# Layer norm, rotary causal attention and capacity-limited top-6 mixture of experts

A Trainium2 kernel in raw Bass, and a series of changes to it. Each change is traced through the code, then its result is given.

A Python list, `SCHED`, names every stage once, and the engine queues printed here walk that list in order, each issuing its own part of a stage. Matrix products that pass through the shared PSUM banks are numbered by `ring_counts`; `ring_full`, `act_emptied` and `dve_emptied` hand each bank between the tensor engine and the scalar or vector engine that empties it. Tokens are routed to 64 experts in 16 groups of four, the sync queue writes the experts' rows to `y_rows`, and the pool queue gathers six rows per token into four `gb` buffers guarded by `gb_in` and `gb_used`. Each 128-token chunk of `acc` is completed by a `fin` stage and a `comb` stage. `acc_done` counts those stages, and the four `fsh` stages, in schedule order, and each `store` waits for the larger of the two counts of its chunk.

## The inputs

The reference program's inputs, by name, type and shape:

~~~text
L0_attn_x: float32 [4, 512, 256]
L0_attn_wq: float32 [256, 256]
L0_attn_wk: float32 [256, 256]
L0_attn_wv: float32 [256, 256]
L0_attn_wo: float32 [256, 256]
L0_ffn_gate_w: float32 [64, 256]
L0_ffn_w_gate: float32 [64, 256, 176]
L0_ffn_w_up: float32 [64, 256, 176]
L0_ffn_w_down: float32 [64, 176, 256]
L0_ffn_sw_gate: float32 [256, 352]
L0_ffn_sw_up: float32 [256, 352]
L0_ffn_sw_down: float32 [352, 256]
~~~

## The kernel

This version passes the check below. Parts that the changes do not touch are left out, as marked.

~~~python
from contextlib import ExitStack
import concourse.bass as bass
from concourse import mybir
ALU = mybir.AluOpType
ACT = mybir.ActivationFunctionType
AX = mybir.AxisListType
F32 = mybir.dt.float32
BF16 = mybir.dt.bfloat16
U32 = mybir.dt.uint32
P = 128
B, S, D = 4, 512, 256
T = B * S
NC = T // P
CB = S // P
H, DK = 16, 16
HB = P // DK
E, TOPK, CAP, I = 64, 6, 32, 176
IH = I // 2
IS = 2 * I
EG = P // CAP
NG = E // EG
NU = B * 2
NA = 2 * NU
NT = 6
KQ = NT * DK
KM = KQ + 3
EPS = 1e-5
BIG = 3.0e38
SM = [(0, 128), (128, 128), (256, 96)]
NDV = 2 + 3 * EG
C_ID, C_COS, C_SIN, C_BASE, C_OWN, C_PERM, C_TRI, C_M1, C_M2, C_IDS, C_END = (
    0, 128, 640, 1152, 1216, 1220, 1348, 1476, 1604, 1732, 1764)
def score_fills():
    first = [(qc, h, n) for qc, n in ((0, 4), (1, 2), (2, 1), (3, 1)) for h in range(0, 4, n)]
    second = [(kc, h, n) for kc, n in ((0, 1), (1, 1), (2, 2), (3, 4)) for h in range(0, 4, n)]
    return first, second
FIRST, SECOND = score_fills()
NF = len(FIRST)
PT_OFF = [0, 4 * 512, 4 * (512 + 384), 4 * (512 + 384 + 256)]
PT_W = 4 * (512 + 384 + 256 + 128)
MAX_Q = ((0, 1, 2), (3, 4, 5), (6, 7, 8), (9, 10))
EXP_Q = ((), (0, 1, 2), (3, 4, 5, 6), (7, 8, 9, 10))
def schedule():
    out = [("ln", 0)] + [("wT", i) for i in range(5)] + [("xT", c) for c in range(CB)] + [("ln", 1), ("proj", 0)]
    for c in range(CB, NC):
        out += [("xT", c), ("lg", c - CB)]
    out += [("lg", NC - CB + i) for i in range(CB)]
    out += [("route", 0), ("qk", 0), ("V", 0), ("weights", 0), ("sh", (0, 0)), ("pos", 0), ("pos", 1)]
    out += [("att", (0, 0)), ("att", (0, 1)), ("hot", 0), ("att", (0, 2)), ("att", (0, 3)), ("oh", 0),
            ("proj", 1), ("hot", 1), ("mT", 0), ("sh", (0, 1)),
            ("att", (1, 0)), ("att", (1, 1)), ("oh", 1), ("hot", 2), ("att", (1, 2)), ("att", (1, 3)), ("oh", 2), ("hot", 3),
            ("mT", 1), ("qk", 1), ("sh", (0, 2)), ("oh", 3), ("disp", 0), ("slots", 0), ("wperm", 0)]
    SUMS = [(12, 3)] + [(13, q) for q in range(4)] + [(14, 1), (14, 2), (14, 3)] + [(s, q) for s in (15, 16) for q in range(4)]
    PROJ_STEPS = (2, 4, 6, 7, 8, 9)
    for s in range(2, NA + 3):
        experts = []
        for g in (2 * (s - 3), 2 * (s - 3) + 1) if s >= 3 else ():
            experts.append([("xg", g), ("gu", g), ("aT", g), ("dn", g)] if g < NG else [])
        experts = experts or [[], []]
        fill = []
        if s in PROJ_STEPS:
            fill.append(("proj", 2 + PROJ_STEPS.index(s)))
        if s % 4 == 1 and s < NA:
            fill.append(("V", s // 4))
        if 6 < s < NA - 1 and s % 4 != 2:
            fill.append(("sh", ((s - 3) // 4, (s - 3) % 4)))
        if s in (NA - 1, NA):
            fill += [("sh", (B - 1, m)) for m in ((0, 1) if s == NA - 1 else (2,))]
        if 6 <= s < NA + 2 and s % 4 == 2:
            fill += [("fin", s - 6 + i) for i in range(CB)]
        if s < NA + 2:
            for q in range(4):
                out.append(("att", (s, q)))
                if s >= 4 and s % 2 == 0:
                    out.append(("norm", ((s - 4) // 2, q)))
                if s == NA + 1:
                    out += [("norm", (NU - 1, q)), ("fsh", NC - CB + q), ("fin", NC - CB + q)]
                if (s, q) in SUMS:
                    c = SUMS.index((s, q))
                    out += [("comb", c)] + [("gather", c + CB)] * (c + CB < NC)
                if s == 3 and q == 1:
                    out.append(("qk", 2))
                out += experts[0][q:q + 1]
                if q >= 3:
                    out += experts[1][:1]
                    experts[1] = experts[1][1:]
        unit = (s - 3) // 2 if s >= 3 and s % 2 == 1 else NU
        if unit < NU - 1:
            out.append(("take", unit))
        if s < NA:
            out += fill[:1] + [("mT", s)]
            fill = fill[1:]
        while experts[1] or fill:
            out += experts[1][:1] + fill[:1]
            experts[1], fill = experts[1][1:], fill[1:]
        if s % 2 == 0 and 4 <= s and s // 2 + 1 < NU:
            out.append(("qk", s // 2 + 1))
        if s == 11:
            out += [("gather", i) for i in range(CB)]
        if s in (13, 14, 16):
            out += [("store", CB * {13: 0, 14: 1, 16: 2}[s] + i) for i in range(CB)]
    out += [("store", c) for c in range(12, NC)]
    return out
SCHED = schedule()
RING = {"wT": (1, "act"), "xT": (1, "act"), "lg": (1, "act"), "pos": (1, "dve"), "wperm": (1, "act"),
        "proj": (2, "dve"), "V": (2, "act"), "mT": (1, "act"), "xg": (1, "act"), "gu": (1, "dve"),
        "aT": (1, "act"), "dn": (1, "act"), "sh": (2, "dve"), "fsh": (1, "dve"), "fin": (1, "dve")}
EARLY_BANKS = 5
def ring_counts():
    fill, emptied, banks, before, count, last = {}, [], [], [], {"act": 0, "dve": 0}, {}
    early = True
    for stage in SCHED:
        early = early and stage[0] != "att"
        if stage[0] in RING:
            fill[stage] = len(emptied)
            k, engine = RING[stage[0]]
            for _ in range(k):
                n = len(emptied)
                count[engine] += 1
                emptied.append((engine, count[engine]))
                banks.append(n % (EARLY_BANKS if early else 2))
                before.append(last.get(banks[n]))
                last[banks[n]] = n
    return fill, emptied, banks, before
FILL, EMPTIED, BANKS, BEFORE = ring_counts()
LAST_EARLY = FILL[("pos", 1)]
def program(nc, x, wq, wk, wv, wo, gate_w, w_gate, w_up, w_down, sw_gate, sw_up, sw_down, const, out):
    xn_rows = nc.dram_tensor("xn_rows", (T, D), F32, kind="Internal").ap()
    y_rows = nc.dram_tensor("y_rows", (1 + E * CAP, D), F32, kind="Internal").ap()
    parts_d = nc.dram_tensor("parts_d", (2, 2, 3, DK, HB, S), BF16, kind="Internal").ap()
    with ExitStack() as ctx:
        def sb(name, shape, dt=F32):
            return ctx.enter_context(nc.sbuf_tensor(name, shape, dt))
        def bank(name):
            return ctx.enter_context(nc.psum_tensor(name, [P, 512], F32))
        def sem(name):
            return ctx.enter_context(nc.semaphore(name))
        cst = sb("cst", [P, C_END])
        cstb = sb("cstb", [P, C_END - C_TRI], BF16)
        identb = sb("identb", [P, P], BF16)
        onesb = sb("onesb", [P, P], BF16)
        onehat = sb("onehat", [P, 2, 32])
        graw = sb("graw", [E, D])
        wT = sb("wT", [P, 4, 2, D])
        gT = sb("gT", [P, 2, E])
        swg = sb("swg", [P, 2, IS])
        swu = sb("swu", [P, 2, IS])
        swd = sb("swd", [P, 3, D])
        acc = sb("acc", [P, NC, D])
        xnT = sb("xnT", [P, 2, T])
        st6 = sb("st6", [P, B, CB, 6])
        mv = sb("mv", [P, B, CB, 2])
        vareps = sb("vareps", [P, B, CB])
        std = sb("std", [P, B, CB])
        rstd = sb("rstd", [P, B, CB])
        newton = sb("newton", [P, B, CB])
        def carver(region):
            at = [0]
            def carve(n, dt=F32):
                lo = at[0]
                at[0] += n if dt == F32 else n // 2
                return region[:, lo:at[0]] if dt == F32 else region[:, lo:at[0]].bitcast(dt)
            return carve
        probs = sb("probs", [P, PT_W])
        att_mem = sb("att_mem", [P, CB * H * 32 + 2 * S + 3 * S])
        carve = carver(att_mem)
        vhat = carve(CB * H * 32).rearrange("p (c h w) -> p c h w", c=CB, h=H)
        aT = carve(2 * S).rearrange("p (k t) -> p k t", k=2)
        hT = carve(3 * S).rearrange("p (m t) -> p m t", m=3)
        carve = carver(att_mem)
        xn = carve(NC * D).rearrange("p (c d) -> p c d", c=NC)
        wgu_mem = sb("wgu_mem", [P, 2 * 2 * EG * 2 * I])
        carve = carver(wgu_mem)
        L = carve(NC * (E + 2)).rearrange("p (c e) -> p c e", c=NC)
        key = L[:, :, 0:E]
        Lrep = carve(NC * (E + 2)).rearrange("p (c e) -> p c e", c=NC)
        valid = Lrep[:, :, 0:E]
        mask = carve(NC * E, BF16).rearrange("p (c e) -> p c e", c=NC)
        cum = carve(NC * E, BF16).rearrange("p (c e) -> p c e", c=NC)
        ex = carve(NC * E).rearrange("p (c e) -> p c e", c=NC)
        pos1 = carve(NC * E, BF16).rearrange("p (c e) -> p c e", c=NC)
        carve = carver(wgu_mem)
        wraw = carve(8 * D).rearrange("p (w o d) -> p w o d", w=4, o=2)
        top8 = sb("top8", [P, NC, 8])
# ... lines 185 to 224 left out
        NGB = 4
# ... lines 226 to 235 left out
        xn_out = sem("xn_out")
        const_b = sem("const_b"); rsum_ready = sem("rsum_ready"); pool_set = sem("pool_set");
        var_ready = sem("var_ready"); std_ready = sem("std_ready")
        xn_ready = sem("xn_ready")
# ... lines 240 to 262 left out
        def emptied(eng, stage, k=None):
            n = FILL[stage] + (RING[stage[0]][0] - 1 if k is None else k)
            engine, count = EMPTIED[n]
            eng.wait_ge(act_emptied if engine == "act" else dve_emptied, count)
        def filled(eng, stage, k=0):
            n = FILL[stage] + k
            eng.wait_ge(ring_full, n + 1)
            return ring[BANKS[n]]
        order = {}
        for kind, arg in SCHED:
            order[(kind, arg)] = sum(1 for k2, _ in order if k2 == kind)
        ident = cst[:, C_ID:C_ID + P]
        tri = cstb[:, 0:P]
        mask_qk = cstb[:, P:2 * P]
        mask_kq = cstb[:, 2 * P:3 * P]
        ids = cstb[:, 3 * P:3 * P + 2 * NC].rearrange("p (c t) -> p c t", t=2)
        cosT = cst[:, C_COS:C_COS + S]
        sinT = cst[:, C_SIN:C_SIN + S]
        x_v = x.rearrange("b (c p) d -> b p c d", p=P)
        xn_v = xn_rows.rearrange("(b c p) d -> b p c d", p=P, c=CB)
        out_v = out.rearrange("b (c p) d -> b c p d", p=P)
        def acc_count(c, kind):
            n = 0
            for k2, a2 in SCHED:
                if k2 in ("fin", "fsh", "comb"):
                    n += 1
                    if k2 == kind and a2 == c:
                        return n
        def split(engine, link, i):
            link(engine.tensor_add(rot1[:, i, :], rot1[:, i, :], rot2[:, i, :]))
            link(engine.tensor_copy(parts[:, i, 0, :], rot1[:, i, :]))
            link(engine.tensor_tensor(rot1[:, i, :], rot1[:, i, :], parts[:, i, 0, :], ALU.subtract))
            link(engine.tensor_copy(parts[:, i, 1, :], rot1[:, i, :]))
            engine.tensor_tensor(parts[:, i, 2, :], rot1[:, i, :], parts[:, i, 1, :], ALU.subtract
                                 ).then_inc(parts_ready, 1)
        def split_count(a):
            return 2 * (a + 1)
        block = ctx.enter_context(nc.Block())
        @block.sync
        def _(sp):
            sp.dma_start(acc[:, 0:CB, :], x_v[0]).then_inc(x_in[0], 16)
            sp.dma_start(cst[:, 0:C_COS], const[:, 0:C_COS]).then_inc(id_in, 16)
            for i, w in enumerate((wq, wk, wv, wo)):
                sp.dma_start(wraw[:, i, :, :], w.rearrange("(o p) d -> p o d", p=P)).then_inc(w_in, 16)
            sp.dma_start(graw[:, :], gate_w).then_inc(w_in, 16)
            sp.dma_start(cst[:, C_COS:C_END], const[:, C_COS:C_END]).then_inc(c_in, 16)
            for b in range(1, B):
                sp.dma_start(acc[:, CB * b:CB * b + CB, :], x_v[b]).then_inc(x_in[b], 16)
            sp.dma_start(swg[:, :, :], sw_gate.rearrange("(p k) i -> p k i", k=2)).then_inc(sw_in, 16)
            sp.dma_start(swu[:, :, :], sw_up.rearrange("(p k) i -> p k i", k=2)).then_inc(sw_in, 16)
            for m, (m0, mw) in enumerate(SM):
                sp.dma_start(swd[0:mw, m, :], sw_down[m0:m0 + mw, :]).then_inc(sw_in, 16)
            def load_experts(G):
                buf = G % 2
                if G >= 2:
                    emptied(sp, ("gu", G - 2))
                elif G == 0:
                    sp.wait_ge(slots_ready, 1)
                    sp.wait_ge(onehot_ready, 4)
                for i, w in enumerate((w_gate, w_up)):
                    sp.dma_start(wgu[:, buf, i, :, :, :].rearrange("p e k i -> p e (k i)"),
                                 w[EG * G:EG * G + EG].rearrange("e (p k) i -> p e (k i)", k=2)
                                 ).then_inc(wgu_in[buf], 16)
                if G >= 2:
                    emptied(sp, ("dn", G - 2))
                else:
                    sp.wait_ge(onehot_used, 4)
                sp.dma_start(wdn[0:IH, buf, :, :, :].rearrange("p e k d -> p e (k d)"),
                             w_down[EG * G:EG * G + EG].rearrange("e (p k) d -> p e (k d)", k=2)
                             ).then_inc(wdn_in[buf], 16)
            for kind, a in SCHED:
                if kind == "lg" and a == NC - 1:
                    for b in range(B):
                        sp.wait_ge(xn_ready, CB * (b + 1))
                        sp.dma_start(xn_v[b], xn[:, CB * b:CB * b + CB, :]).then_inc(xn_out, 16)
                elif kind == "slots":
                    load_experts(0)
                    load_experts(1)
                    sp.wait_ge(pool_set, 1)
                    sp.dma_start(y_rows[0:1, :], zrow[:, :]).then_inc(z_out, 16)
                elif kind == "proj":
                    buf = a % 2
                    sp.wait_ge(parts_ready, split_count(a))
                    if a >= 2:
                        sp.wait_ge(qk_in[buf], 9 * 16 * (a // 2))
                    for i in range(2):
                        for t in range(3):
                            sp.dma_start(parts_d[buf, i, t].rearrange("d h n -> h d n"),
                                         parts[:, i, t, :]).then_inc(parts_out, 16)
                elif kind == "qk":
                    buf = a % 2
                    sp.wait_ge(parts_out, 6 * 16 * (a + 1))
                    if a >= 2:
                        sp.wait_ge(sc_full, NF * (2 * a - 2))
                    for t, src in enumerate((0, 0, 0, 1, 1, 2)):
                        sp.dma_start(q6[DK * t:DK * t + DK, buf, :, :], parts_d[buf, 0, src]
                                     ).then_inc(qk_in[buf], 16)
                    for t0, n in ((0, 3), (3, 2), (5, 1)):
                        sp.dma_start(k6[DK * t0:DK * (t0 + n), buf, :, :],
                                     parts_d[buf, 1, 0:n].rearrange("t d h n -> (t d) h n")
                                     ).then_inc(qk_in[buf], 16)
                elif kind == "dn":
                    emptied(sp, ("dn", a))
                    sp.dma_start(y_rows[1 + P * a:1 + P * a + P, :], ys[:, a % 2, :]).then_inc(y_out[a % 2], 16)
                    if a + 2 < NG:
                        load_experts(a + 2)
                elif kind == "store":
                    sp.wait_ge(acc_done, max(acc_count(a, "fin"), acc_count(a, "comb")))
                    sp.dma_start(out_v[a // CB, a % CB], acc[:, a, :]).then_inc(out_done, 16)
            sp.wait_ge(out_done, 16 * NC)
        @block.gpsimd
        def _(pool):
            links = [0]
            def link(ins):
                links[0] += 1
                ins.then_inc(pool_chain, 1)
                pool.wait_ge(pool_chain, links[0])
            nc.gpsimd.memset(zrow[:, :], 0.0).then_inc(pool_set, 1)
            nc.gpsimd.memset(onesb[:, :], 1.0).then_inc(pool_set, 1)
            link(nc.gpsimd.memset(onehat[:, :, :], 0.0))
            for i in range(2):
                nc.gpsimd.memset(onehat[:, i, DK * i:DK * i + DK], 1.0).then_inc(pool_set, 1)
            emptied(pool, ("wT", 3))
            nc.gpsimd.memset(L[:, :, E:E + 2], BIG).then_inc(pool_set, 1)
            pool.wait_ge(pool_set, 5)
            nc.gpsimd.memset(k6[KQ:P, :, :, :], 1.0).then_inc(pool_set, 1)
            pool.wait_ge(pool_set, 6)
            nc.gpsimd.memset(cum[:, 0, :], 0.0).then_inc(pool_set, 1)
            def gather_tokens(G):
                if G >= 4:
                    emptied(pool, ("xg", G - 4))
                pool.indirect_dma_start(out=xg[:, G % 4, :], out_offset=None, in_=xn_rows,
                                        in_offset=bass.IndirectOffsetOnAxis(ap=toku[:, G:G + 1], axis=0)
                                        ).then_inc(xg_in[G % 4], 16)
            for kind, a in SCHED:
                if kind == "proj":
                    for i in range(1 if a == 0 else 2):
                        pool.wait_ge(rot_ready, 2 * a + i + 1)
                        if a >= 1 and i == 0:
                            pool.wait_ge(parts_out, 6 * 16 * a)
                        split(nc.gpsimd, link, i)
                elif kind == "weights":
                    pool.wait_ge(rsum_ready, 1)
                    rb = rsum[:, :].rearrange("p (c o) -> p c o", o=1).broadcast_to([P, NC, E])
                    link(nc.gpsimd.tensor_tensor(ex[:, :, :], ex[:, :, :], rb, ALU.mult))
                    exg = ex[:, :, :].rearrange("p c (g e) -> p (c g) e", e=EG)
                    dg = disp[:, :, :, :].rearrange("p c g n -> p (c g) n")
                    part = [dg[:, :, 2 + EG * t:2 + EG * t + EG] for t in range(3)]
                    link(nc.gpsimd.tensor_copy(part[0], exg))
                    link(nc.gpsimd.tensor_tensor(exg, exg, part[0], ALU.subtract))
                    link(nc.gpsimd.tensor_copy(part[1], exg))
                    link(nc.gpsimd.tensor_tensor(part[2], exg, part[1], ALU.subtract))
                    idb = ids.rearrange("p c (o t) -> p c o t", o=1).broadcast_to([P, NC, NG, 2])
                    pool.wait_ge(const_b, 2)
                    nc.gpsimd.tensor_copy(disp[:, :, :, 0:2], idb).then_inc(weights_ready, 1)
                elif kind == "disp":
                    pool.wait_ge(tok_ready, 1)
                    pool.wait_ge(onehot_used, 4)
                    for G in range(4):
                        gather_tokens(G)
                elif kind == "xT" and a == NC - 1:
                    pool.wait_ge(xn_out, 16 * B)
                    emptied(pool, (kind, a))
                    nc.gpsimd.memset(vhat[:, :, :, :], 0.0).then_inc(pool_set, 1)
                elif kind == "xg" and a + 4 < NG:
                    gather_tokens(a + 4)
                elif kind == "gather":
                    if a == 0:
                        pool.wait_ge(slots_ready, 1)
                        pool.wait_ge(z_out, 16)
                        for i in range(2):
                            pool.wait_ge(y_out[i], 16 * (NG // 2))
                    if a >= NGB:
                        pool.wait_ge(gb_used, a - NGB + 1)
                    for k in range(TOPK):
                        pool.indirect_dma_start(out=gb[a % NGB][:, k, :], out_offset=None, in_=y_rows,
                                                in_offset=bass.IndirectOffsetOnAxis(
                                                    ap=slotu[:, a, k:k + 1], axis=0)
                                                ).then_inc(gb_in[a % NGB], 16)
        @block.scalar
        def _(act):
            act.wait_ge(id_in, 16)
            nc.scalar.activation(identb[:, :], ident, ACT.Copy).then_inc(const_b, 1)
            tanhs = 0
            for kind, a in SCHED:
                if kind == "wT":
                    r = filled(act, (kind, a))
                    if a < 4:
                        nc.scalar.activation(wT[:, a, :, :].rearrange("p k d -> p (k d)"), r[:, :],
                                             ACT.Copy).then_inc(act_emptied, 1)
                    else:
                        nc.scalar.activation(gT[:, :, :].rearrange("p k e -> p (k e)"), r[:, 0:2 * E],
                                             ACT.Copy).then_inc(act_emptied, 1)
                elif kind == "xT":
                    if a == 0 or a == CB:
                        bs = slice(0, 1) if a == 0 else slice(1, B)
                        act.wait_ge(var_ready, bs.stop)
                        nc.scalar.activation(std[:, bs, :], vareps[:, bs, :], ACT.Sqrt).then_inc(std_ready, 1)
                    r = filled(act, (kind, a))
                    nc.scalar.activation(xnT[:, :, P * a:P * a + P],
                                         r[:, 0:2 * P].rearrange("p (k t) -> p k t", k=2),
                                         ACT.Copy).then_inc(act_emptied, 1)
                elif kind == "lg":
                    r = filled(act, (kind, a))
                    nc.scalar.activation(L[:, a, 0:E], r[:, 0:E], ACT.Copy).then_inc(act_emptied, 1)
                elif kind == "route":
                    act.wait_ge(c_in, 16)
                    nc.scalar.activation(cstb[:, :], cst[:, C_TRI:C_END], ACT.Copy).then_inc(const_b, 1)
                    act.wait_ge(negtop_ready, 1)
                    emptied(act, ("lg", NC - 1))
                    for c in range(NC):
                        nc.scalar.activation(ex[:, c, :], L[:, c, 0:E], ACT.Exp, bias=negtop[:, c:c + 1],
                                             accum_out=exsum[:, c:c + 1]).then_inc(ex_ready, 1)
                elif kind == "V":
                    if a == 0:
                        act.wait_ge(pool_set, 8)
                    else:
                        act.wait_ge(pv_done, CB * 4 * a)
                    for i in range(2):
                        r = filled(act, (kind, a), i)[:, :].rearrange("p (c h2 e d) -> p c h2 e d", c=2, e=2, d=DK)
                        vv = vhat[:, 2 * i:2 * i + 2, :, :].rearrange("p c (h2 e) w -> p c h2 e w", e=2)
                        for cc in range(2):
                            for e in range(2):
                                last = nc.scalar.activation(vv[:, cc, :, e, DK * e:DK * e + DK],
                                                            r[:, cc, :, e, :], ACT.Copy)
                        last.then_inc(act_emptied, 1)
                elif kind == "take":
                    b, blk = a // 2, a % 2
                    act.wait_ge(pv_done, CB * (2 * a + 2))
                    if b >= 1 and blk == 0:
                        emptied(act, ("fin", CB * b - 1))
                    if a >= 1:
                        act.wait_ge(norm_done, CB * a)
                    nc.scalar.activation(denom[:, :], pD[:, :], ACT.Copy)
                    nc.scalar.activation(aT[:, blk, :], pO[:, :], ACT.Copy).then_inc(taken, 1)
                elif kind == "mT":
                    if a >= 2:
                        act.wait_ge(m_in[a % 2], 48 * (a // 2))
                    r = filled(act, (kind, a))
                    nc.scalar.activation(mrow[:, a % 2, :], r[:, :].bitcast(BF16)[0:12, 0:S],
                                         ACT.Copy).then_inc(act_emptied, 1)
                    emptied(act, (kind, a))
                    for t in range(3):
                        act.dma_start(q6[KQ + t:KQ + t + 1, a // 2 % 2, a % 2::2, :],
                                      mrow[4 * t:4 * t + 4, a % 2, :]).then_inc(m_in[a % 2], 16)
                elif kind == "att" and 1 <= a[0] <= NA:
                    g = a[0] - 1
                    for i in EXP_Q[a[1]]:
                        kc, h0, n = SECOND[i]
                        act.wait_ge(sc_full, NF * g + i + 1)
                        if g >= 1:
                            act.wait_ge(pv_done, CB * (g - 1) + kc + 1)
                        w = S - P * kc
                        o = PT_OFF[kc] + h0 * w
                        nc.scalar.activation(probs[:, o:o + n * w], psc[(NF * g + i) % 2][:, 0:n * w],
                                             ACT.Exp, scale=DK ** -0.5).then_inc(exp_done, 1)
                elif kind == "xg":
                    r = filled(act, (kind, a))
                    if a >= 2:
                        emptied(act, ("gu", a - 2))
                    nc.scalar.activation(xgT[:, a % 2, :, :].rearrange("p k t -> p (k t)"), r[:, 0:2 * P],
                                         ACT.Copy).then_inc(act_emptied, 1)
                elif kind == "gu":
                    r = filled(act, (kind, a))
                    if a >= 1:
                        emptied(act, ("gu", a - 1))
                    nc.scalar.activation(th[:, :], r[:, 0:I], ACT.Tanh, scale=0.5).then_inc(tanh_ready, 1)
                elif kind == "aT":
                    r = filled(act, (kind, a))
# ... lines 532 to 553 left out
        def _(dve):
            links = [0]
            def link(ins):
                links[0] += 1
                ins.then_inc(dve_chain, 1)
                dve.wait_ge(dve_chain, links[0])
            def variances(b):
                dve.wait_ge(x_in[b], 16)
                for c in range(CB):
                    last = nc.vector.bn_stats(st6[:, b, c, :], acc[:, CB * b + c, :])
                link(last)
                for c in range(CB):
                    last = nc.vector.bn_aggr(mv[:, b, c, :], st6[:, b, c, :])
                link(last)
                nc.vector.tensor_scalar(vareps[:, b, :], mv[:, b, :, 1], EPS, None, ALU.add).then_inc(var_ready, 1)
            shs = 0
            for kind, a in SCHED:
# ... lines 571 to 584 left out
                elif kind == "route":
                    emptied(dve, ("lg", NC - 1))
                    dve.wait_ge(pool_set, 7)
                    for c in range(NC):
                        last = nc.vector.max(top8[:, c, :], L[:, c, :])
# ... lines 590 to 601 left out
                elif kind == "pos":
# ... lines 603 to 606 left out
                    cs = slice(8 * a, 8 * a + 8)
                    base = cst[:, C_BASE:C_BASE + E].rearrange("p (o e) -> p o e", o=1).broadcast_to([P, 8, E])
                    link(nc.vector.scalar_tensor_tensor(valid[:, cs, :], r, float(CAP), mask[:, cs, :],
                                                        ALU.is_lt, ALU.mult))
# ... lines 611 to 626 left out
                elif kind == "disp":
# ... lines 628 to 633 left out
                    link(nc.vector.tensor_tensor(w3[:, :, :], w3[:, :, :], got[:, :, 2 + 2 * EG:NDV], ALU.add))
                    own = cst[:, C_OWN:C_OWN + EG].rearrange("p (o e) -> p o e", o=1).broadcast_to([P, NG, EG])
                    link(nc.vector.tensor_tensor(w3[:, :, :], w3[:, :, :], own, ALU.mult))
                    nc.vector.tensor_reduce(wgot[:, :], w3[:, :, :], AX.X, ALU.add).then_inc(tok_ready, 1)
# ... lines 638 to 726 left out
        def _(pe):
            def wait_emptied(n):
                engine, count = EMPTIED[n]
                pe.wait_ge(act_emptied if engine == "act" else dve_emptied, count)
            def claim(stage, k=0):
                n = FILL[stage] + k
                if BEFORE[n] is not None:
                    wait_emptied(BEFORE[n])
                return ring[BANKS[n]]
# ... lines 736 to 763 left out
            def values_begin(g):
                u = g // 2
                emptied(pe, ("V", u // 2))
                if g % 2 == 0 and u >= 1:
                    pe.wait_ge(taken, u)
            def values(g, kc, which):
                u, hg = g // 2, g % 2
                w = S - P * kc
                for n in which:
                    j = n % 4
                    if n == 0:
                        pe.wait_ge(exp_done, NF * g + max(i for i in range(NF) if SECOND[i][0] == kc) + 1)
                    v = vhat[:, kc, HB * (u % 2) + 2 * j + hg, :] if n < 4 else onehat[:, hg, :]
                    dst = pO if n < 4 else pD
                    o = PT_OFF[kc] + w * j
# ... lines 779 to 785 left out
            for kind, a in SCHED:
# ... lines 787 to 809 left out
                elif kind == "pos":
                    r = claim((kind, a))
                    pe.wait_ge(const_b, 2)
                    pe.wait_ge(pool_set, 2)
                    pe.wait_ge(cum_ready, NC - 1)
                    for c in range(8 * a, 8 * a + 8):
# ... lines 816 to 829 left out
                elif kind == "wperm":
                    r = claim((kind, a))
                    pe.wait_ge(tok_ready, 2)
                    nc.tensor.matmul(r[:, 0:NG], cst[:, C_PERM:C_PERM + P], wgot[:, :], start=True, stop=True
                                     ).then_inc(ring_full, 1)
                elif kind == "proj":
# ... lines 836 to 862 left out
                elif kind == "att":
# ... lines 864 to 866 left out
                    if q == 1 and 1 <= g <= NA:
                        pe.wait_ge(m_in[(g - 1) % 2], 48 * ((g - 1) // 2 + 1))
                        if g == 1:
                            pe.wait_ge(pool_set, 6)
                            for n in range(EARLY_BANKS):
                                wait_emptied(LAST_EARLY - n)
# ... lines 873 to 934 left out
def constants(np):
    f = np.float32
    c = np.zeros((P, C_END), f)
    c[:, C_ID:C_ID + P] = np.eye(P, dtype=f)
    inv = f(10000.0) ** (f(-2.0) * np.arange(DK // 2, dtype=f) / f(DK))
    ang = (np.arange(S, dtype=f)[:, None] * inv[None, :].astype(f)).astype(f)
    row = (np.arange(P) % DK) // 2
    sign = np.where(np.arange(P) % 2 == 0, f(-1), f(1))
    c[:, C_COS:C_COS + S] = np.cos(ang).T[row]
    c[:, C_SIN:C_SIN + S] = np.sin(ang).T[row] * sign[:, None]
    c[:, C_BASE:C_BASE + E] = (CAP * np.arange(E) + 1)[None, :]
    p = np.arange(P)
    c[:, C_OWN:C_OWN + EG] = p[:, None] % EG == np.arange(EG)[None, :]
    c[p, C_PERM + p % EG * CAP + p // EG] = 1
    c[:, C_TRI:C_TRI + P] = p[:, None] < p[None, :]
    c[:, C_M1:C_M1 + P] = np.where(p[None, :] > p[:, None], f(-1e30), f(0))
    c[:, C_M2:C_M2 + P] = np.where(p[:, None] > p[None, :], f(-1e30), f(0))
    c[:, C_IDS:C_IDS + 2 * NC:2] = np.arange(NC)[None, :]
    c[:, C_IDS + 1:C_IDS + 2 * NC:2] = p[:, None]
    return c
_INS = ["L0_attn_x", "L0_attn_wq", "L0_attn_wk", "L0_attn_wv", "L0_attn_wo", "L0_ffn_gate_w", "L0_ffn_w_gate",
        "L0_ffn_w_up", "L0_ffn_w_down", "L0_ffn_sw_gate", "L0_ffn_sw_up", "L0_ffn_sw_down"]
def kernel(**inputs):
# ... lines 958 to 962 left out
    for name in _INS + ["const"]:
        a = constants(_np) if name == "const" else _np.ascontiguousarray(inputs[name])
        arrays[f"in_{name}"] = a
        args.append(nc.dram_tensor(f"in_{name}", a.shape, F32, kind="ExternalInput").ap())
    out = nc.dram_tensor("out0", (B, S, D), F32, kind="ExternalOutput").ap()
# ... lines 968 to 971 left out
~~~

## The check

Each version is built for the chip and then run in the instruction-level simulator with its race detector on. The run must end, and the outputs must be finite and agree with the reference within bounds. A version can fail by a data race (a PSUM bank conflict among them), a semaphore race, a deadlock, NaN or inf, wrong values, a read of memory that it has not written, or a refusal by the build. The simulator fills memory that was never written with NaN and refuses most reads of bytes that still belong to an earlier tile.

## Change 1, to the kernel above

~~~diff
--- before.py
+++ after.py
@@ -50,7 +50,6 @@
             ("proj", 1), ("hot", 1), ("mT", 0), ("sh", (0, 1)),
             ("att", (1, 0)), ("att", (1, 1)), ("oh", 1), ("hot", 2), ("att", (1, 2)), ("att", (1, 3)), ("oh", 2), ("hot", 3),
             ("mT", 1), ("qk", 1), ("sh", (0, 2)), ("oh", 3), ("disp", 0), ("slots", 0), ("wperm", 0)]
-    SUMS = [(12, 3)] + [(13, q) for q in range(4)] + [(14, 1), (14, 2), (14, 3)] + [(s, q) for s in (15, 16) for q in range(4)]
     PROJ_STEPS = (2, 4, 6, 7, 8, 9)
     for s in range(2, NA + 3):
         experts = []
@@ -75,8 +74,8 @@
                     out.append(("norm", ((s - 4) // 2, q)))
                 if s == NA + 1:
                     out += [("norm", (NU - 1, q)), ("fsh", NC - CB + q), ("fin", NC - CB + q)]
-                if (s, q) in SUMS:
-                    c = SUMS.index((s, q))
+                c = 4 * (s - 12) + q - 2
+                if 0 <= c < NC:
                     out += [("comb", c)] + [("gather", c + CB)] * (c + CB < NC)
                 if s == 3 and q == 1:
                     out.append(("qk", 2))
@@ -379,14 +378,11 @@
                 pool.wait_ge(pool_chain, links[0])
             nc.gpsimd.memset(zrow[:, :], 0.0).then_inc(pool_set, 1)
             nc.gpsimd.memset(onesb[:, :], 1.0).then_inc(pool_set, 1)
-            link(nc.gpsimd.memset(onehat[:, :, :], 0.0))
-            for i in range(2):
-                nc.gpsimd.memset(onehat[:, i, DK * i:DK * i + DK], 1.0).then_inc(pool_set, 1)
             emptied(pool, ("wT", 3))
             nc.gpsimd.memset(L[:, :, E:E + 2], BIG).then_inc(pool_set, 1)
-            pool.wait_ge(pool_set, 5)
+            pool.wait_ge(pool_set, 3)
             nc.gpsimd.memset(k6[KQ:P, :, :, :], 1.0).then_inc(pool_set, 1)
-            pool.wait_ge(pool_set, 6)
+            pool.wait_ge(pool_set, 4)
             nc.gpsimd.memset(cum[:, 0, :], 0.0).then_inc(pool_set, 1)
             def gather_tokens(G):
                 if G >= 4:
@@ -423,7 +419,7 @@
                 elif kind == "xT" and a == NC - 1:
                     pool.wait_ge(xn_out, 16 * B)
                     emptied(pool, (kind, a))
-                    nc.gpsimd.memset(vhat[:, :, :, :], 0.0).then_inc(pool_set, 1)
+                    nc.gpsimd.memset(vhat[:, :, :, :], 1.0).then_inc(pool_set, 1)
                 elif kind == "xg" and a + 4 < NG:
                     gather_tokens(a + 4)
                 elif kind == "gather":
~~~

The change replaces the `SUMS` lookup with a formula for placing `comb`, deletes the memsets of `onehat`, lowers two `pool_set` waits on the pool queue, and fills `vhat` with 1.0. Two things are to be checked: whether `pool_set` reaches every count the `route`, `V` and `att` stages wait for, and whether `onehat` is written with the pattern that `values` multiplies into `pD`.

The pool queue now increments `pool_set` for `zrow`, `onesb`, the last columns of `L`, `k6`, `cum[:, 0, :]` and `vhat`: six increments in the whole program. Its own waits, for 3 behind `L` and for 4 behind `k6`, are met. The vector queue's `route` stage still holds `dve.wait_ge(pool_set, 7)`, and the scalar queue's `V` stage holds `act.wait_ge(pool_set, 8)`. Six is the ceiling, so neither wait can ever pass. The vector queue is in order, so it stops at `route` for good, one increment short, and every queue that needs its later work stops behind it.

The deleted lines wrote `onehat`: zeros, then ones in 16 columns per half. `values` still reads `onehat[:, hg, :]` into `pD`, a read of memory filled with NaN. The `vhat` fill is a further fault: `V` overwrites 16 of each 32 columns, and the other 16 now hold 1.0 and go into `pO`. Both would act in `values`, and `values_begin` waits on `emptied(pe, ("V", u // 2))`, behind the wait for 8. The run deadlocks at `route` before either is met.

Verdict: it deadlocks.

Result: the version deadlocked.

~~~text
DeadlockException: Deadlock detected!
simulate(): machine quiescent with 54 timeline(s) still parked — deadlock:
  core 0 I-1005: parked on SemWait { wait: SyncWait { sync_type: semaphore, id: 119, ant_name: Some("negtop_ready"), wait_mode: sem_ge_imm, wait_value: Some(1), wait_reg: None }, receive_overhead_ns: 4 }
  core 0 I-2043: parked on SemWait { wait: SyncWait { sync_type: semaphore, id: 111, ant_name: Some("pool_set"), wait_mode: sem_ge_imm, wait_value: Some(7), wait_reg: None }, receive_overhead_ns: 7 }
  core 0 I-2044: parked on DeviceAcquire { device: Engine { engine: DVE, component: WAIT_STAGE }, role: OTHER, parts: DeviceParts { mask: 65535, mode: 0 } }
  core 0 I-2045: parked on DeviceAcquire { device: Engine { engine: DVE, component: WAIT_STAGE }, role: OTHER, parts: DeviceParts { mask: 65535, mode: 0 } }
[cut]
~~~

## Change 2, to the kernel above

~~~diff
--- before.py
+++ after.py
@@ -50,7 +50,7 @@
             ("proj", 1), ("hot", 1), ("mT", 0), ("sh", (0, 1)),
             ("att", (1, 0)), ("att", (1, 1)), ("oh", 1), ("hot", 2), ("att", (1, 2)), ("att", (1, 3)), ("oh", 2), ("hot", 3),
             ("mT", 1), ("qk", 1), ("sh", (0, 2)), ("oh", 3), ("disp", 0), ("slots", 0), ("wperm", 0)]
-    SUMS = [(12, 3)] + [(13, q) for q in range(4)] + [(14, 1), (14, 2), (14, 3)] + [(s, q) for s in (15, 16) for q in range(4)]
+    SUMS = [(11, 3), (12, 1), (12, 3)] + [(13, q) for q in range(4)] + [(14, 3)] + [(s, q) for s in (15, 16) for q in range(4)]
     PROJ_STEPS = (2, 4, 6, 7, 8, 9)
     for s in range(2, NA + 3):
         experts = []
@@ -75,8 +75,8 @@
                     out.append(("norm", ((s - 4) // 2, q)))
                 if s == NA + 1:
                     out += [("norm", (NU - 1, q)), ("fsh", NC - CB + q), ("fin", NC - CB + q)]
-                if (s, q) in SUMS:
-                    c = SUMS.index((s, q))
+                c = 4 * (s - 12) + q - 2
+                if 0 <= c < NC:
                     out += [("comb", c)] + [("gather", c + CB)] * (c + CB < NC)
                 if s == 3 and q == 1:
                     out.append(("qk", 2))
~~~

The change rewrites the `SUMS` list and then places each `comb`, with its following `gather`, by the formula `4 * (s - 12) + q - 2` instead of by that list. Two things are to be checked: whether the formula yields each chunk once and after its `gather`, and whether `acc_done` counts each chunk's `fin` and `comb` in whatever order they fall before its `store`.

At `(12, 2)` the formula gives 0, and it rises by one with each `q`. Chunks 0–1 fall in step 12, 2–5 in 13, 6–9 in 14, 10–13 in 15, and 14–15 at `(16, 0)` and `(16, 1)`; `0 <= c < NC` cuts off the rest, and the edited list is no longer read. Gathers 0–3 are appended at the end of step 11, and `gather` c + 4 stands directly behind `comb` c. The pool wait for `gb_used` at `a - NGB + 1` therefore needs only combs 0 to a − 4, all scheduled earlier. Each chunk is placed once, behind its gather, and no wait points forward.

`acc_count` numbers `fin` 0–7 as 1–8, `comb` 0–9 as 9–18, `fin` 8–11 as 19–22, `comb` 10–15 as 23–28, and the `fsh`/`fin` pairs of step 17 as 29–36. Chunks 8 and 9 have `comb` first, as chunks 12–15 have in the kernel above, so their stores wait for 19 and 20, their `fin` counts. `store` 3 in step 13 waits for 12, `store` 7 in step 14 for 16, and `store` 11 in step 16 for 24. Each count is scheduled ahead of its store, and the `max` covers both stages in either order.

Verdict: it passes the check.

Result: the version passed the check.

## Change 3, to the kernel above

~~~diff
--- before.py
+++ after.py
@@ -50,7 +50,7 @@
             ("proj", 1), ("hot", 1), ("mT", 0), ("sh", (0, 1)),
             ("att", (1, 0)), ("att", (1, 1)), ("oh", 1), ("hot", 2), ("att", (1, 2)), ("att", (1, 3)), ("oh", 2), ("hot", 3),
             ("mT", 1), ("qk", 1), ("sh", (0, 2)), ("oh", 3), ("disp", 0), ("slots", 0), ("wperm", 0)]
-    SUMS = [(12, 3)] + [(13, q) for q in range(4)] + [(14, 1), (14, 2), (14, 3)] + [(s, q) for s in (15, 16) for q in range(4)]
+    SUMS = [(12, 2), (12, 3)] + [(13, q) for q in range(4)] + [(14, 1), (14, 2), (14, 3)] + [(s, q) for s in (15, 16) for q in range(4)][:7]
     PROJ_STEPS = (2, 4, 6, 7, 8, 9)
     for s in range(2, NA + 3):
         experts = []
~~~

The change adds `(12, 2)` to the front of `SUMS` and cuts the last entry of its tail, so each `comb` takes an earlier place in the schedule. Two things are to be checked: whether `SUMS` still gives all `NC` chunks one place each, and whether `acc` and `acc_done` stay right for chunk 8, whose `comb` now precedes its `fin`.

The slice `[:7]` binds to the last list alone, so the parts hold 2 + 4 + 3 + 7 = 16 distinct pairs, equal to `NC`. Chunks 0–1 fall at `(12, 2)` and `(12, 3)`, 2–5 in step 13, 6–8 at `(14, 1)` to `(14, 3)`, 9–12 in step 15 and 13–15 at `(16, 0)` to `(16, 2)`. Gathers 0–3 close step 11, ahead of `comb` 0, and `gather` c + 4 follows `comb` c, so its `gb_used` count of c + 1 comes from stages already scheduled. Every chunk has one place.

`acc_count` gives `fin` 0–7 the numbers 1–8, `comb` 0–8 the numbers 9–17, and `fin` 8–11, appended after the `q` loop of step 14, the numbers 18–21. `store` 8 therefore waits for max(18, 17) = 18, which covers both stages, and it stands at the end of step 16. The kernel above contains both orders: chunks 12–15 take `comb` in step 16 and `fin` in step 17, while chunks 0–11 take `fin` first. `store` 3 waits for 12 in step 13 and `store` 7 for 16 in step 14, both already scheduled, so `acc` is complete at each store.

Verdict: it passes the check.

Result: the version passed the check.

## Change 4, to the kernel above

~~~diff
--- before.py
+++ after.py
@@ -50,7 +50,7 @@
             ("proj", 1), ("hot", 1), ("mT", 0), ("sh", (0, 1)),
             ("att", (1, 0)), ("att", (1, 1)), ("oh", 1), ("hot", 2), ("att", (1, 2)), ("att", (1, 3)), ("oh", 2), ("hot", 3),
             ("mT", 1), ("qk", 1), ("sh", (0, 2)), ("oh", 3), ("disp", 0), ("slots", 0), ("wperm", 0)]
-    SUMS = [(12, 3)] + [(13, q) for q in range(4)] + [(14, 1), (14, 2), (14, 3)] + [(s, q) for s in (15, 16) for q in range(4)]
+    SUMS = [(12, 1), (12, 2), (12, 3)] + [(13, q) for q in range(4)] + [(14, 1), (14, 3)] + [(s, q) for s in (15, 16) for q in range(4)][:7]
     PROJ_STEPS = (2, 4, 6, 7, 8, 9)
     for s in range(2, NA + 3):
         experts = []
~~~

The change adds `(12, 1)` and `(12, 2)` to `SUMS`, drops `(14, 2)` and the final entry, and so moves every `comb` stage earlier. Two things are to be checked: whether each `comb` follows the `gather` that fills its `gb` buffer, and whether every `store` waits for an `acc_done` count covering both the `fin` and the `comb` of its chunk.

The list holds 3 + 4 + 2 + 7 = 16 pairs: `comb` 0–2 at `(12, 1)` to `(12, 3)`, 3–6 in step 13, 7 at `(14, 1)`, 8 at `(14, 3)`, 9–12 in step 15 and 13–15 at `(16, 0)` to `(16, 2)`. Gathers 0–3 are appended when step 11 closes, so `gather` 0 precedes `(12, 1)`. Each later `gather` c + 4 stands directly behind `comb` c and waits for `gb_used` at c + 1, which combs 0 to c supply. The six DMAs that fill a `gb` buffer are therefore always queued before the `comb` that takes it.

`acc_count` numbers `fin` 0–7 as 1–8, `comb` 0–8 as 9–17, `fin` 8–11 as 18–21, `comb` 9–15 as 22–28, and the `fsh`/`fin` pairs of step 17 as 29–36. Closing step 13, `store` 3 waits for max(4, 12) = 12. Closing step 14, `store` 7 waits for max(8, 16) = 16. Closing step 16, `store` 8, whose chunk now takes `comb` before `fin` as chunks 12–15 do in the kernel above, waits for max(18, 17) = 18 and `store` 11 for max(21, 24) = 24. `store` 15 waits for 36. Each maximum takes in both stages of its chunk, and both precede the store in `SCHED`.

Verdict: it passes the check.

Result: the version passed the check.

## Change 5, to the kernel above

~~~diff
--- before.py
+++ after.py
@@ -50,7 +50,7 @@
             ("proj", 1), ("hot", 1), ("mT", 0), ("sh", (0, 1)),
             ("att", (1, 0)), ("att", (1, 1)), ("oh", 1), ("hot", 2), ("att", (1, 2)), ("att", (1, 3)), ("oh", 2), ("hot", 3),
             ("mT", 1), ("qk", 1), ("sh", (0, 2)), ("oh", 3), ("disp", 0), ("slots", 0), ("wperm", 0)]
-    SUMS = [(12, 3)] + [(13, q) for q in range(4)] + [(14, 1), (14, 2), (14, 3)] + [(s, q) for s in (15, 16) for q in range(4)]
+    SUMS = [(11, 3), (12, 1), (12, 3)] + [(13, q) for q in range(4)] + [(14, 3)] + [(s, q) for s in (15, 16) for q in range(4)]
     PROJ_STEPS = (2, 4, 6, 7, 8, 9)
     for s in range(2, NA + 3):
         experts = []
~~~

The change rewrites `SUMS` so that the first `comb` falls at `(11, 3)`, the second at `(12, 1)`, and only one remains in step 14. Two things are to be checked: whether `gather` 0 is issued on the pool queue ahead of any wait on `gb_used` that depends on `comb` 0, and whether chunk 7 is summed before its `store`.

At `(11, 3)` the lookup gives `c` = 0, so `schedule` appends `("comb", 0)` and at once `("gather", 4)`. Gathers 0–3 come from `if s == 11:`, which runs after the `q` loop of that step. The pool queue thus meets `gather` 4 first. Since 4 >= `NGB`, it executes `pool.wait_ge(gb_used, 1)`, with `gb_used` at 0, because `comb` 0 gives the first count. `comb` 0 takes `gb[0]`, whose six gathers each add 16 to `gb_in[0]`, 96 in all. Those six belong to `gather` 0, queued behind the wait.

The circle is closed: the vector queue holds at `comb` 0 for 96 on `gb_in[0]`, the pool queue holds ahead of `gather` 0 for 1 on `gb_used`, and each count comes only from the other. The Trainium skill's PSUM page calls the vector and pool queues strict FIFO, so neither can step past. Banks that the vector engine should empty then stay full, and the tensor queue stops behind it.

`comb` 7 falls at `(14, 3)`, ahead of `store` 7 at the end of step 14. That place is in order, but the run deadlocks in step 11.

Verdict: it deadlocks.

Result: the version deadlocked.

~~~text
DeadlockException: Deadlock detected!
simulate(): machine quiescent with 8 timeline(s) still parked — deadlock:
  Core 0: DVE waits for PL, PL waits for DVE.
  Core 0: DVE is stuck at I-3012 (TensorReduce, kernel.py:721): gb_in0 (Sem158) is 0 and must be >= 96. PL I-623 (DMACopy, kernel.py:438) would add 16, but comes 1 instruction after I-622, where PL is stuck; 23 more instructions would add to it.
  Core 0: PL is stuck at I-622 (RegisterMove, just before kernel.py:438): gb_used (Sem162) is 0 and must be >= 1. DVE I-3012 (TensorReduce, kernel.py:721) would add 1, but DVE is stuck at it; 15 more instructions would add to it.
[cut]
~~~
